# Graph convolution layer and hard-routed expert FFN with residuals, fp32

A Trainium2 kernel in raw Bass, and a series of changes to it. Each change is traced through the code, then its result is given.

`sync` streams the 8192 by 8192 `adj` through three `raw` buffers. `scalar` and `vector` sum its rows, and `vector` transposes each chunk into pieces held in `turned`, `g` or `prod` slots chosen when the program is built. `vector` normalises each strip of `x`, `tensor` projects it and `vector` scales it into `g`; `tensor` multiplies pieces in the order of `product`: phase 1 interleaves with the sums, and phase 2 reads the remaining pieces a second time. Phase 2 is a step loop in which `steps_at` places the FFN steps `message`, `flip`, `route`, `choose`, `experts` and `emit` between products on `tensor`, `vector` and `scalar`. Semaphores order the engines: `piece_turned` tells `tensor` that a piece is ready, and the `slot_free` wait on `piece_used` tells `vector` that a slot may be overwritten.

## The reference

~~~python
import numpy as np
import jax
import jax.numpy as jnp
def _softmax(x, axis=-1):
    return jax.nn.softmax(x, axis=axis)
def _gelu(x):
    return jax.nn.gelu(x, approximate=True)
def _silu(x):
    return jax.nn.silu(x)
def _sigmoid(x):
    return jax.nn.sigmoid(x)
def _layernorm(x, axis=-1, eps=1e-05):
    m = jnp.mean(x, axis=axis, keepdims=True)
    v = jnp.var(x, axis=axis, keepdims=True)
    return (x - m) / jnp.sqrt(v + eps)
def _scatter_add(tgt, idx, src, axis=0):
    return tgt.at[idx].add(src)
def _segment_sum(src, seg, n):
    return jax.ops.segment_sum(src, seg, n)
kernel_name = 'mk_adj_ffn_d1_adj_r2_e019e5'
def setup_inputs(seed: int=0):
    np.random.seed(seed)
    _w = jnp.asarray
    def _rec_inputs():
        import jax
        import jax.numpy as jnp
        _gk = jax.random.key(seed)
        x = -0.0005207 + 1.001 * jax.random.normal(jax.random.fold_in(_gk, 1), (8192, 128), jnp.float32)
        _a = jax.random.bernoulli(jax.random.fold_in(_gk, 2), 0.000488281, (8192, 8192))
        _a = jnp.logical_or(_a, jnp.swapaxes(_a, -1, -2))
        _a = jnp.logical_or(_a, jnp.eye(8192, dtype=bool))
        _af = _a.astype(jnp.float32)
        _af = _af * jax.random.uniform(jax.random.fold_in(_gk, 3), (8192, 8192), jnp.float32, 0.05, 1)
        adj = _af
        return (x, adj)
    x, adj = _rec_inputs()
    def _L0_gnn_setup():
        import jax, jax.numpy as jnp
        import numpy as np
        N = 4096
        F_IN = 128
        F_OUT = 128
        key = jax.random.key(seed)
        k1, k2, k3 = jax.random.split(key, 3)
        H = jax.random.normal(k1, (N, F_IN), dtype=jnp.float32)
        A_tilde = jax.random.uniform(k2, (N, N), dtype=jnp.float32)
        limit = np.sqrt(6.0 / (F_IN + F_OUT)).astype(np.float32)
        W = jax.random.uniform(k3, (F_IN, F_OUT), dtype=jnp.float32, minval=-limit, maxval=limit)
        return {'H': H, 'A_tilde': A_tilde, 'W': W}
    _L0_gnn_all = _L0_gnn_setup()
    _L0_gnn_in = {k: v for k, v in _L0_gnn_all.items() if k in ('W',)}
    del _L0_gnn_all
    def _L0_ffn_setup():
        import jax, jax.numpy as jnp
        import numpy as np
        B, K, D = (256, 16, 128)
        E = 32
        H = int(D * 0.25)
        key = jax.random.key(seed)
        ks = jax.random.split(key, 7)
        d_rs = D ** (-0.5)
        h_rs = H ** (-0.5)
        x = jax.random.normal(ks[0], (B, K, D), dtype=jnp.float32)
        router_w = jax.random.uniform(ks[1], (E, D), jnp.float32, -d_rs, d_rs)
        router_b = jax.random.uniform(ks[2], (E,), jnp.float32, -d_rs, d_rs)
        W1 = jax.random.uniform(ks[3], (E, D, H), jnp.float32, -h_rs, h_rs)
        b1 = jax.random.uniform(ks[4], (E, H), jnp.float32, -h_rs, h_rs)
        W2 = jax.random.uniform(ks[5], (E, H, D), jnp.float32, -d_rs, d_rs)
        b2 = jax.random.uniform(ks[6], (E, D), jnp.float32, -d_rs, d_rs)
        return {'x': x, 'router_w': router_w, 'router_b': router_b, 'W1': W1, 'b1': b1, 'W2': W2, 'b2': b2}
    _L0_ffn_all = _L0_ffn_setup()
    _L0_ffn_in = {k: v for k, v in _L0_ffn_all.items() if k in ('router_w', 'router_b', 'W1', 'b1', 'W2', 'b2')}
    del _L0_ffn_all
    return {'x': x, 'adj': adj, 'L0_gnn_W': _L0_gnn_in['W'], 'L0_ffn_router_w': _L0_ffn_in['router_w'], 'L0_ffn_router_b': _L0_ffn_in['router_b'], 'L0_ffn_W1': _L0_ffn_in['W1'], 'L0_ffn_b1': _L0_ffn_in['b1'], 'L0_ffn_W2': _L0_ffn_in['W2'], 'L0_ffn_b2': _L0_ffn_in['b2']}
def reference(x, adj, L0_gnn_W, L0_ffn_router_w, L0_ffn_router_b, L0_ffn_W1, L0_ffn_b1, L0_ffn_W2, L0_ffn_b2):
    import jax
    import jax.numpy as jnp
    def _L0_gnn_ref(H, A_tilde, W):
        import jax, jax.numpy as jnp
        import numpy as np
        N = 4096
        F_IN = 128
        F_OUT = 128
        d_inv_sqrt = jnp.sum(A_tilde, axis=1) ** (-0.5)
        A_norm = d_inv_sqrt[:, None] * A_tilde * d_inv_sqrt[None, :]
        H_next = A_norm @ H @ W
        return jax.nn.relu(H_next)
    def _L0_ffn_ref(x, router_w, router_b, W1, b1, W2, b2):
        import jax, jax.numpy as jnp
        import numpy as np
        B, K, D = (256, 16, 128)
        E = 32
        H = int(D * 0.25)
        xf = x.reshape(-1, D)
        logits = xf @ router_w.T + router_b
        idx = jnp.argmax(logits, axis=-1)
        w1t = jnp.take(W1, idx, axis=0)
        h = jnp.einsum('nd,ndh->nh', xf, w1t) + jnp.take(b1, idx, axis=0)
        h = jax.nn.relu(h)
        w2t = jnp.take(W2, idx, axis=0)
        out = jnp.einsum('nh,nhd->nd', h, w2t) + jnp.take(b2, idx, axis=0)
        out = jax.nn.relu(out)
        return out.reshape(x.shape)
    x = x + _L0_gnn_ref(_layernorm(x, axis=-1), adj, L0_gnn_W)
    x = x + _L0_ffn_ref(_layernorm(x, axis=-1)[None], L0_ffn_router_w, L0_ffn_router_b, L0_ffn_W1, L0_ffn_b1, L0_ffn_W2, L0_ffn_b2)[0]
    return x
_drawn_inputs = setup_inputs
def setup_inputs(seed=0):
    import zlib
    import numpy as np
    out = dict(_drawn_inputs(seed))
    spreads = {}
    factors = {'L0_ffn_b1': 4.286}
    for name, (base, spread) in spreads.items():
        noise = np.random.default_rng([zlib.crc32(name.encode()), seed]).standard_normal(out[name].shape)
        drawn = base * np.exp(spread * noise) if base else spread * noise
        out[name] = jnp.asarray(drawn.astype(out[name].dtype))
    for name, factor in factors.items():
        out[name] = (out[name] * factor).astype(out[name].dtype)
    return out
~~~

## The kernel

This version passes the check below.

~~~python
from contextlib import ExitStack
import concourse.bass as bass
from concourse import mybir
def gnn_ffn_kernel(nc, x, adj, gnn_w, router_w, router_b, w1, b1, w2, b2, out):
    F32, BF16 = mybir.dt.float32, mybir.dt.bfloat16
    ALU, ACT, AX = mybir.AluOpType, mybir.ActivationFunctionType, mybir.AxisListType
    N, D = x.shape
    E, _, HID = w1.shape
    P = 128
    SQ = 32
    A = B = P // SQ
    G = A * B
    ROWS = G * SQ
    STRIPS = N // ROWS
    TQ = 4
    QS = STRIPS // TQ
    HB = B // 2
    CW = HB * TQ * SQ
    KEEP = [4] * 4 + [3] * 7 + [2] * 5
    EC = P // HID
    SLICES = E // EC
    EPS = 1e-5
    BIG = 1e30
    RAW = 3
    SLOTS = 20
    SLOTS2 = 13
    BANKS1, BANKS2 = 5, 4
    ACT_GROUPS = 11
    LOOK = 10
    SLACK = 6
    LATE = 4
    def kept(s, t):
        return t <= s + KEEP[s]
    chunks1 = [(s, q, h) for s in range(STRIPS) for q in reversed(range(QS)) for h in range(2)]
    order2 = [s for s in reversed(range(STRIPS)) if not kept(s, STRIPS - 1)]
    chunks2 = [(s, q, h) for s in order2 for q in range(QS) if not kept(s, TQ * q + TQ - 1) for h in range(2)]
    chunks = chunks1 + chunks2
    def pieces_of(n):
        s, q, h = chunks[n]
        return [(s, t, h) for t in range(TQ * q, TQ * q + TQ) if kept(s, t) == (n < len(chunks1))]
    turned_order = [p for n in range(len(chunks)) for p in pieces_of(n)]
    landed = {p: i for i, p in enumerate(turned_order)}
    left = {s: [p for p in turned_order if p[0] == s and p[1] < s] for s in range(STRIPS)}
    column = {s: [(r, s, h) for r in range(s + 1) if kept(r, s) for h in range(2)] for s in range(STRIPS)}
    phase1 = [p for s in range(STRIPS) for p in left[s] + column[s]]
    phase2 = turned_order[len(phase1):]
    product = phase1 + phase2
    N1 = len(phase1)
    place = {p: i for i, p in enumerate(product)}
    def ends(part):
        found = {}
        for p in part:
            found[p[0]] = (found.get(p[0], (p,))[0], p)
        return found
    opens = {f for part in (phase1, phase2) for f, _ in ends(part).values()}
    done_1 = {s: place[l] + 1 for s, (_, l) in ends(phase1).items()}
    done_2 = {s: place[l] + 1 for s, (_, l) in ends(phase2).items()}
    closes = {l for part in (phase1, phase2) for _, l in ends(part).values()}
    before = {s: place[(left[s] + column[s])[max(0, len(left[s]) - LATE)]] for s in range(STRIPS)}
    slots = [("turned", k, len(product)) for k in range(SLOTS)]
    slots += [("g", s, before[s]) for s in range(0, STRIPS, 2)]
    slots += [("prod", s, done_1[s]) for s in range(0, STRIPS, 2)]
    slot_of, slot_free = {}, {}
    last = dict.fromkeys(slots, -1)
    reached = 0
    for i, p in enumerate(turned_order):
        while landed[product[reached]] < i:
            reached += 1
        free = [k for k in slots if place[p] < k[2] and (i < N1 or k[1] < SLOTS2)]
        k = min(free, key=lambda k: (0, k[2]) if last[k] < reached - SLACK else (1, last[k]))
        slot_of[p], slot_free[p] = k, last[k] + 1
        last[k] = place[p]
    saved_1 = {s: s + 1 for s in range(STRIPS)}
    saved_2 = {s: STRIPS + 1 + i for i, s in enumerate(order2)}
    save_at = {}
    for s in range(STRIPS):
        save_at.setdefault(max(t for t in range(STRIPS) if kept(s, t)) + 1, []).append(s)
    ffn = [s for s in range(STRIPS) if s not in order2] + order2
    start = [(len(phase2) - 1) * n // (STRIPS - 1) for n in range(STRIPS)]
    STEP = (0, 3, 5, 7, 9)
    for n, s in enumerate(ffn):
        assert s not in order2 or start[n] >= done_2[s] - 1 - N1
    steps_at = {}
    QUARTERS = 4
    for n in range(STRIPS):
        if 0 < n < STRIPS:
            steps_at.setdefault(start[n], []).append(("emit", n - 1))
        for k, d in enumerate(STEP[:4]):
            steps_at.setdefault(start[n] + d, []).append((("message", "flip", "route", "choose")[k], n))
        for c in range(QUARTERS):
            steps_at.setdefault(start[n] + STEP[4], []).append(("experts", n, c))
    end = len(phase2) - 1
    assert start[-1] == end and start[-2] + STEP[3] < end
    for i in [i for i in steps_at if i >= start[-2] + STEP[4]]:
        del steps_at[i]
    m, n = STRIPS - 2, STRIPS - 1
    steps_at[end] = [("message", n), ("experts", m, 0), ("experts", m, 1), ("flip", n), ("experts", m, 2),
                     ("route", n), ("experts", m, 3), ("choose", n), ("emit", m)]
    steps_at[end] += [("experts", n, c) for c in range(QUARTERS)] + [("emit", n)]
    steps_at[start[-2] + STEP[0]] = [("emit", m - 1), ("message", m)]
    TAIL = end + 1
    adj_v = adj.rearrange("(q g t r) c -> q t r g c", q=QS, g=G, t=TQ, r=SQ)
    x_v = x.rearrange("(q a b t r) f -> q t a r b f", q=QS, a=A, b=B, t=TQ, r=SQ)
    out_v = out.rearrange("(q a b t r) f -> q t a r b f", q=QS, a=A, b=B, t=TQ, r=SQ)
    ctx = ExitStack()
    with ctx:
        def sb(name, shape, dt=F32):
            return ctx.enter_context(nc.sbuf_tensor(name, shape, dt))
        def sem(name):
            return ctx.enter_context(nc.semaphore(name))
        raw = sb("raw", [P, RAW, G, CW])
        turned = sb("turned", [P, SLOTS, HB, ROWS])
        g = sb("g", [P, STRIPS, B, D])
        prod = sb("prod", [P, STRIPS, ROWS])
        rowscale = sb("rowscale", [P, STRIPS, B])
        root = sb("root", [P, B])
        part = sb("part", [P, 2, G, 2 * QS])
        part_q = sb("part_q", [P, G])
        ident = sb("ident", [P, P])
        quads = sb("quads", [P, A, SQ])
        eps = sb("eps", [P, 1])
        w_sb = sb("w_sb", [P, D])
        rw_nat = sb("rw_nat", [E, D])
        rw_t = sb("rw_t", [P, E])
        rb = sb("rb", [P, E])
        b1_nat = sb("b1_nat", [SLICES, P])
        b1_t = sb("b1_t", [P, SLICES])
        b2_sb = sb("b2_sb", [3 * E, D])
        b2_rest = sb("b2_rest", [3 * E, D])
        b2_part = sb("b2_part", [3 * E, 3, D], BF16)
        b2_sum = sb("b2_sum", [3 * E, D], BF16)
        off = sb("off", [E, E, HID], BF16)
        count = sb("count", [P, B, E])
        xs = sb("xs", [P, 2, B, D])
        stats = sb("stats", [P, B, 6])
        mv = sb("mv", [P, B, 2])
        rstd = sb("rstd", [P, 2, B])
        y_t1 = sb("y_t1", [P, B * P])
        best = sb("best", [P, B])
        first = sb("first", [P, B])
        def spare(k, at, size):
            return turned[:, SLOTS2 + k, :, :].rearrange("p b r -> p (b r)")[:, at:at + size]
        w1_sb = spare(0, 0, E * HID).rearrange("p (e h) -> p e h", e=E)
        w2_sb = spare(1, 0, SLICES * D).rearrange("p (c d) -> p c d", c=SLICES)
        hid = spare(2, 0, 2 * B * P).rearrange("p (k r) -> p k r", k=2)
        x1 = spare(3, 0, 2 * B * D).rearrange("p (k b d) -> p k b d", k=2, b=B)
        y_t = [y_t1[:, :], spare(4, 0, B * P)]
        y = spare(6, 0, B * D).rearrange("p (b d) -> p b d", b=B)
        hot_t = [spare(5, k * B * P // 2, B * P // 2).bitcast(BF16)[0:3 * E, :] for k in range(2)]
        logit, hit = (spare(4, B * P + k * B * E, B * E).rearrange("p (b e) -> p b e", b=B) for k in range(2))
        onehot = spare(5, B * P, 3 * B * E).rearrange("p (b k e) -> p b k e", b=B, k=3)
        def slot(p):
            kind, k, _ = slot_of[p]
            if kind == "turned":
                return turned[:, k, :, :]
            return prod[:, k:k + HB, :] if kind == "prod" else g[:, k:k + HB, :, :].rearrange("p k b d -> p k (b d)")
        banks = [ctx.enter_context(nc.psum_tensor(f"bank{i}", [P, 512], F32)) for i in range(8)]
        open_1, open_2 = banks[0:4] + banks[6:7], banks[0:4]
        pz = banks[4:6]
        po = banks[6]
        pm = banks[7]
        raw_in = [sem(f"raw_in{i}") for i in range(RAW)]
        raw_summed = sem("raw_summed")
        raw_by_act = sem("raw_by_act")
        piece_turned = sem("piece_turned")
        piece_used = sem("piece_used")
        prod_saved = sem("prod_saved")
        const_pool = sem("const_pool")
        const_dma = sem("const_dma")
        experts_in = sem("experts_in")
        const_turned = sem("const_turned")
        const_kept = sem("const_kept")
        x_in = [sem(f"x_in{i}") for i in range(2)]
        norm_var = sem("norm_var")
        norm_root = sem("norm_root")
        ln_ready = sem("ln_ready")
        ln_turned = sem("ln_turned")
        ln_t_kept = sem("ln_t_kept")
        xw_ready = sem("xw_ready")
        sums_part = sem("sums_part")
        sums_full = sem("sums_full")
        sums_root = sem("sums_root")
        g_ready = sem("g_ready")
        dve_chain = sem("dve_chain")
        b2_split = sem("b2_split")
        f_prod_turned = sem("f_prod_turned")
        f_msg = sem("f_msg")
        f_y = sem("f_y")
        f_y_turned = sem("f_y_turned")
        f_y_t = sem("f_y_t")
        f_logits = sem("f_logits")
        f_onehot = sem("f_onehot")
        f_hot_turned = sem("f_hot_turned")
        f_hot = sem("f_hot")
        f_z = sem("f_z")
        f_hid = sem("f_hid")
        f_o_part = sem("f_o_part")
        f_ffn_t = sem("f_ffn_t")
        f_out_turned = sem("f_out_turned")
        f_res = sem("f_res")
        stored = [sem(f"stored{i}") for i in range(2)]
        def as_read(bank):
            return bank[:, :].rearrange("p (a b r) -> p a b r", a=A, b=B)
        def by_share(v):
            return v.rearrange("p (b a r) -> p a b r", a=A, b=B)
        CONST_DMAS = 7
        CHUNK_IN = 16 * A
        block = ctx.enter_context(nc.Block())
        @block.sync
        def _(sp):
            for n, (s, q, h) in enumerate(chunks):
                if n >= RAW:
                    m = n - RAW
                    if pieces_of(m):
                        sp.wait_ge(piece_turned, landed[pieces_of(m)[-1]] + 1)
                    else:
                        sp.wait_ge(raw_summed, m + 1)
                    if m < len(chunks1):
                        sp.wait_ge(raw_by_act, ACT_GROUPS * (m + 1))
                for a in range(A):
                    col = (q * A + a) * 2 * CW + h * CW
                    sp.dma_start(raw[SQ * a:SQ * a + SQ, n % RAW, :, :],
                                 adj_v[s // TQ, s % TQ, :, :, col:col + CW]).then_inc(raw_in[n % RAW], 16)
        @block.gpsimd
        def _(pool):
            pool.memset(ident[:, :], 0.0).then_inc(const_pool, 1)
            pool.memset(quads[:, :, :], 0.0).then_inc(const_pool, 1)
            pool.memset(off[:, :, :], 0.0).then_inc(const_pool, 1)
            pool.memset(eps[:, :], EPS).then_inc(const_pool, 1)
            pool.wait_ge(const_pool, 4)
            pool.iota(count[:, :, :], pattern=[[0, B], [1, E]], base=-E, channel_multiplier=0,
                      allow_small_or_imprecise_dtypes=True).then_inc(const_pool, 1)
            pool.affine_select(out=ident[:, :], in_=ident[:, :], compare_op=ALU.not_equal, fill=1.0, base=0,
                               pattern=[[-1, P]], channel_multiplier=1).then_inc(const_pool, 1)
            pool.affine_select(out=off[:, :, :], in_=off[:, :, :], compare_op=ALU.is_equal, fill=-BIG, base=0,
                               pattern=[[1, E], [0, HID]], channel_multiplier=-1).then_inc(const_pool, 1)
            for a in range(A):
                pool.affine_select(out=quads[:, :, :], in_=quads[:, :, :], compare_op=ALU.not_equal, fill=1.0,
                                   base=-SQ * a, pattern=[[0, A], [-1, SQ]], channel_multiplier=1)\
                    .then_inc(const_pool, 1)
                pool.wait_ge(const_pool, 8 + a)
            def load_x(k, s):
                if 2 <= k < STRIPS + 2:
                    pool.wait_ge(ln_turned, k - 1)
                elif k >= 2:
                    pool.wait_ge(f_y, k - 1 - STRIPS)
                for a in range(A):
                    pool.dma_start(xs[SQ * a:SQ * a + SQ, k % 2, :, :], x_v[s // TQ, s % TQ, a])\
                        .then_inc(x_in[k % 2], 16)
            for s in range(STRIPS):
                load_x(s, s)
            load_x(STRIPS, ffn[0])
            pool.wait_ge(piece_used, N1)
            pool.dma_start(w1_sb, w1.rearrange("e d h -> d e h")).then_inc(experts_in, 16)
            pool.dma_start(w2_sb, w2.rearrange("(c e) h d -> (e h) c d", e=EC)).then_inc(experts_in, 16)
            for n in range(STRIPS):
                if n + 1 < STRIPS:
                    load_x(STRIPS + n + 1, ffn[n + 1])
                s = ffn[n]
                pool.wait_ge(f_res, n + 1)
                for a in range(A):
                    pool.dma_start(out_v[s // TQ, s % TQ, a], x1[SQ * a:SQ * a + SQ, n % 2, :, :])\
                        .then_inc(stored[n % 2], 16)
            for i in range(2):
                pool.wait_ge(stored[i], STRIPS // 2 * A * 16)
        @block.scalar
        def _(act):
            act.dma_start(w_sb[:, :], gnn_w).then_inc(const_dma, 16)
            act.dma_start(rw_nat[:, :], router_w).then_inc(const_dma, 16)
            act.dma_start(b1_nat[:, :], b1.rearrange("(c e) h -> c (e h)", e=EC)).then_inc(const_dma, 16)
            for k in range(3):
                act.dma_start(b2_sb[E * k:E * k + E, :], b2).then_inc(const_dma, 16)
            act.dma_start(rb[:, :], router_b.rearrange("(o e) -> o e", o=1).broadcast_to((P, E)))\
                .then_inc(const_dma, 16)
            act.wait_ge(const_turned, 1)
            nc.scalar.activation(rw_t[:, :], pm[:, 0:E], ACT.Copy)
            nc.scalar.activation(b1_t[:, :], pm[:, E:E + SLICES], ACT.Copy).then_inc(const_kept, 1)
            act.wait_ge(const_pool, 4)
            def norm_root_(k):
                act.wait_ge(norm_var, k + 1)
                if k >= 2:
                    act.wait_ge(ln_ready if k <= STRIPS else f_y,
                                k - 1 if k <= STRIPS else k - 1 - STRIPS)
                nc.scalar.activation(rstd[:, k % 2, :], mv[:, :, 1], ACT.Sqrt, bias=eps[:, 0:1])\
                    .then_inc(norm_root, 1)
            def turned_ln(s):
                act.wait_ge(ln_turned, s + 1)
                if s >= 1:
                    act.wait_ge(xw_ready, s)
                nc.scalar.activation(y_t[0], pz[0][:, :], ACT.Copy).then_inc(ln_t_kept, 1)
            def save(s):
                act.wait_ge(piece_used, done_1[s])
                nc.scalar.activation(by_share(prod[:, s, :]), as_read(open_1[s % BANKS1]), ACT.Copy).then_inc(prod_saved, 1)
            discard = [pm[:, i * CW:i * CW + CW] for i in range(2)]
            act.wait_ge(const_kept, 1)
            norm_root_(0)
            for n, (s, q, h) in enumerate(chunks1):
                act.wait_ge(raw_in[n % RAW], CHUNK_IN * (n // RAW + 1))
                if h == 0 and q == QS - 1 and s >= 2:
                    act.wait_ge(sums_part, s - 1)
                for i in range(ACT_GROUPS):
                    k = ACT_GROUPS * n + i
                    if k >= 2:
                        act.wait_ge(raw_by_act, k - 1)
                    nc.scalar.activation(discard[k % 2], raw[:, n % RAW, i, :], ACT.Copy,
                                         accum_out=part[:, s % 2, i, 2 * q + h:2 * q + h + 1])\
                        .then_inc(raw_by_act, 1)
                if h == 1 and q == QS - 1 and s + 1 < STRIPS:
                    norm_root_(s + 1)
                if h == 0 and q == 1:
                    turned_ln(s)
                    for r in save_at.get(s, []):
                        save(r)
                if h == 1 and q == 0:
                    act.wait_ge(sums_full, s + 1)
                    for a in range(A):
                        ins = nc.scalar.activation(root[SQ * a:SQ * a + SQ, :],
                                                   pz[0][SQ * a:SQ * a + SQ, B * a:B * a + B], ACT.Sqrt)
                    ins.then_inc(sums_root, 1)
            for r in save_at[STRIPS]:
                save(r)
            def message(n):
                s = ffn[n]
                act.wait_ge(f_prod_turned, n + 1)
                if n >= 2:
                    act.wait_ge(stored[n % 2], n // 2 * A * 16)
                for b in range(B):
                    ins = nc.scalar.activation(x1[:, n % 2, b, :], pm[:, b * D:b * D + D], ACT.Relu,
                                               scale=rowscale[:, s, b:b + 1])
                ins.then_inc(f_msg, 1)
                norm_root_(STRIPS + n)
            def flip(n):
                act.wait_ge(f_y_turned, n + 1)
                nc.scalar.activation(y_t[n % 2], pm[:, :], ACT.Copy).then_inc(f_y_t, 1)
            def choose(n):
                act.wait_ge(f_hot_turned, n + 1)
                nc.scalar.activation(hot_t[n % 2], pm[0:3 * E, :], ACT.Copy).then_inc(f_hot, 1)
            def experts(n, quarter):
                for c in range(2 * quarter, 2 * quarter + 2):
                    k = SLICES * n + c
                    act.wait_ge(f_z, k + 1)
                    if k >= 2:
                        act.wait_ge(f_o_part, k - 1)
                    nc.scalar.activation(hid[:, k % 2, :], pz[(c + 1) % 2][:, :], ACT.Relu, bias=b1_t[:, c:c + 1])\
                        .then_inc(f_hid, 1)
                if quarter == QUARTERS - 1:
                    act.wait_ge(f_o_part, SLICES * (n + 1))
                    nc.scalar.activation(prod[:, ffn[n], :], po[:, :], ACT.Relu).then_inc(f_ffn_t, 1)
            for i in range(TAIL):
                for what, *n in steps_at.get(i, []):
                    if what == "message":
                        message(*n)
                    elif what == "flip":
                        flip(*n)
                    elif what == "choose":
                        choose(*n)
                    elif what == "experts":
                        experts(*n)
        @block.vector
        def _(dve):
            links = [0]
            def chain(ins):
                links[0] += 1
                ins.then_inc(dve_chain, 1)
                dve.wait_ge(dve_chain, links[0])
            def layer_norm(k, src, dst, done):
                for b in range(B):
                    ins = nc.vector.bn_stats(stats[:, b, :], src[:, b, :])
                chain(ins)
                for b in range(B):
                    ins = nc.vector.bn_aggr(mv[:, b, :], stats[:, b, :])
                ins.then_inc(norm_var, 1)
                dve.wait_ge(norm_root, k + 1)
                chain(nc.vector.reciprocal(rstd[:, k % 2, :], rstd[:, k % 2, :]))
                for b in range(B):
                    ins = nc.vector.tensor_scalar(dst[:, b, :], src[:, b, :], mv[:, b, 0:1], rstd[:, k % 2, b:b + 1],
                                                  ALU.subtract, ALU.mult)
                ins.then_inc(done, 1)
            def norm_x(s):
                dve.wait_ge(x_in[s % 2], 64 * (s // 2 + 1))
                layer_norm(s, xs[:, s % 2, :, :], xs[:, s % 2, :, :], ln_ready)
            def turn(n):
                for p in pieces_of(n):
                    if slot_free[p] > 0:
                        dve.wait_ge(piece_used, slot_free[p])
                    src = raw[:, n % RAW, :, :].rearrange("p g (b t c) -> p g b t c", b=HB, t=TQ)
                    dst = slot(p).rearrange("p b (g r) -> p g b r", r=SQ)
                    nc.vector.transpose(dst, src[:, :, :, p[1] % TQ, :]).then_inc(piece_turned, 1)
            def finish_sums(s):
                dve.wait_ge(sums_root, s + 1)
                chain(nc.vector.reciprocal(rowscale[:, s, :], root[:, :]))
                dve.wait_ge(xw_ready, s + 1)
                nc.vector.tensor_tensor(g[:, s, :, :], pz[1][:, :].rearrange("p (b f) -> p b f", b=B),
                                        rowscale[:, s, :].unsqueeze(2).broadcast_to((P, B, D)),
                                        ALU.mult).then_inc(g_ready, 1)
            dve.wait_ge(const_dma, 16 * CONST_DMAS)
            chain(nc.vector.tensor_copy(b2_part[:, 0, :], b2_sb[:, :]))
            chain(nc.vector.tensor_tensor(b2_rest[:, :], b2_sb[:, :], b2_part[:, 0, :], ALU.subtract))
            chain(nc.vector.tensor_copy(b2_part[:, 1, :], b2_rest[:, :]))
            chain(nc.vector.tensor_tensor(b2_rest[:, :], b2_rest[:, :], b2_part[:, 1, :], ALU.subtract))
            chain(nc.vector.tensor_copy(b2_part[:, 2, :], b2_rest[:, :]))
            for k in range(3):
                ins = nc.vector.tensor_copy(b2_sum[E * k:E * k + E, :], b2_part[E * k:E * k + E, k, :])
            ins.then_inc(b2_split, 1)
            norm_x(0)
            for n, (s, q, h) in enumerate(chunks1):
                dve.wait_ge(raw_in[n % RAW], CHUNK_IN * (n // RAW + 1))
                nc.vector.tensor_reduce(part[:, s % 2, ACT_GROUPS:G, 2 * q + h], raw[:, n % RAW, ACT_GROUPS:G, :],
                                        AX.X, ALU.add).then_inc(raw_summed, 1)
                if h == 1 and q == 0:
                    dve.wait_ge(raw_summed, n + 1)
                    dve.wait_ge(raw_by_act, ACT_GROUPS * (n + 1))
                    if s >= 1:
                        dve.wait_ge(sums_full, s)
                    nc.vector.tensor_reduce(part_q[:, :], part[:, s % 2, :, :], AX.X, ALU.add)\
                        .then_inc(sums_part, 1)
                turn(n)
                if h == 1 and q == 0:
                    finish_sums(s)
                if h == 1 and q == QS - 1 and s + 1 < STRIPS:
                    norm_x(s + 1)
            def turn_chunk(n):
                dve.wait_ge(raw_in[n % RAW], CHUNK_IN * (n // RAW + 1))
                turn(n)
            def merge(s):
                dve.wait_ge(piece_used, done_2[s])
                dve.wait_ge(prod_saved, STRIPS)
                nc.vector.tensor_tensor(by_share(prod[:, s, :]), as_read(open_2[s % BANKS2]),
                                        by_share(prod[:, s, :]), ALU.add).then_inc(prod_saved, 1)
            def message(n):
                k = STRIPS + n
                dve.wait_ge(x_in[k % 2], 64 * (k // 2 + 1))
                dve.wait_ge(f_msg, n + 1)
                chain(nc.vector.tensor_tensor(x1[:, n % 2, :, :], xs[:, k % 2, :, :], x1[:, n % 2, :, :], ALU.add))
                if n >= 1:
                    dve.wait_ge(f_y_turned, n)
                layer_norm(k, x1[:, n % 2, :, :], y, f_y)
            def route(n):
                def wide(v):
                    return v.unsqueeze(2).broadcast_to((P, B, E))
                dve.wait_ge(f_logits, n + 1)
                chain(nc.vector.tensor_tensor(logit[:, :, :], pm[:, 0:B * E].rearrange("p (b e) -> p b e", b=B),
                                              rb[:, :].unsqueeze(1).broadcast_to((P, B, E)), ALU.add))
                chain(nc.vector.tensor_reduce(best[:, :], logit[:, :, :], AX.X, ALU.max))
                chain(nc.vector.tensor_tensor(hit[:, :, :], logit[:, :, :], wide(best[:, :]), ALU.is_equal))
                chain(nc.vector.tensor_tensor(hit[:, :, :], hit[:, :, :], count[:, :, :], ALU.mult))
                chain(nc.vector.tensor_reduce(first[:, :], hit[:, :, :], AX.X, ALU.min))
                if n >= 1:
                    dve.wait_ge(f_hot_turned, n)
                nc.vector.tensor_tensor(onehot, count[:, :, :].unsqueeze(2).broadcast_to((P, B, 3, E)),
                                        first[:, :].unsqueeze(2).unsqueeze(3).broadcast_to((P, B, 3, E)),
                                        ALU.is_equal)\
                    .then_inc(f_onehot, 1)
            def emit(n):
                dve.wait_ge(f_out_turned, n + 1)
                nc.vector.tensor_tensor(x1[:, n % 2, :, :], pz[0][:, :].rearrange("p (b f) -> p b f", b=B),
                                        x1[:, n % 2, :, :], ALU.add).then_inc(f_res, 1)
            todo = list(range(len(chunks1), len(chunks)))
            for i in range(TAIL):
                while todo and landed[pieces_of(todo[0])[-1]] - N1 < i + LOOK:
                    turn_chunk(todo.pop(0))
                if i < len(phase2) and phase2[i] in closes:
                    merge(phase2[i][0])
                for what, *n in steps_at.get(i, []):
                    if what == "message":
                        message(*n)
                    elif what == "route":
                        route(*n)
                    elif what == "emit":
                        emit(*n)
        @block.tensor
        def _(pe):
            pe.wait_ge(const_pool, 11)
            pe.wait_ge(const_dma, 16 * CONST_DMAS)
            nc.tensor.transpose(pm[:, 0:E], rw_nat[:, :], ident[0:E, 0:E])
            nc.tensor.transpose(pm[:, E:E + SLICES], b1_nat[:, :], ident[0:SLICES, 0:SLICES])\
                .then_inc(const_turned, 1)
            pe.wait_ge(const_kept, 1)
            def multiply(p):
                s, t, h = p
                pe.wait_ge(piece_turned, landed[p] + 1)
                if place[p] < N1:
                    bank = open_1[s % BANKS1]
                    if p in opens and s >= BANKS1:
                        pe.wait_ge(prod_saved, saved_1[s - BANKS1])
                else:
                    bank = open_2[s % BANKS2]
                    if p in opens:
                        earlier = [saved_2[r] for r in order2 if r % BANKS2 == s % BANKS2 and r > s]
                        pe.wait_ge(prod_saved, max(earlier, default=STRIPS))
                for b in range(HB):
                    ins = nc.tensor.matmul(bank[:, :], g[:, t, HB * h + b, :], slot(p)[:, b, :],
                                           start=(b == 0 and p in opens), stop=(b == HB - 1 and p in closes))
                ins.then_inc(piece_used, 1)
            def turn_ln(s):
                pe.wait_ge(ln_ready, s + 1)
                if s >= 1:
                    pe.wait_ge(sums_root, s)
                for b in range(B):
                    ins = nc.tensor.transpose(pz[0][:, b * P:b * P + P], xs[:, s % 2, b, :], ident[:, :])
                ins.then_inc(ln_turned, 1)
            def times_w(s):
                pe.wait_ge(ln_t_kept, s + 1)
                if s >= 1:
                    pe.wait_ge(g_ready, s)
                for b in range(B):
                    ins = nc.tensor.matmul(pz[1][:, b * D:b * D + D], y_t[0][:, b * P:b * P + P], w_sb[:, :],
                                           start=True, stop=True)
                ins.then_inc(xw_ready, 1)
            def sum_quads(s):
                pe.wait_ge(sums_part, s + 1)
                nc.tensor.matmul(pz[0][:, 0:G], quads[:, :, :], part_q[:, :], start=True, stop=True)\
                    .then_inc(sums_full, 1)
            turn_ln(0)
            for s in range(STRIPS):
                late = max(0, len(left[s]) - LATE)
                for p in left[s][:late]:
                    multiply(p)
                times_w(s)
                sum_quads(s)
                for p in left[s][late:]:
                    multiply(p)
                pe.wait_ge(g_ready, s + 1)
                for p in column[s]:
                    multiply(p)
                if s + 1 < STRIPS:
                    turn_ln(s + 1)
            def message(n):
                s = ffn[n]
                pe.wait_ge(prod_saved, saved_2.get(s, STRIPS))
                if n >= 1:
                    pe.wait_ge(f_hot, n)
                for b in range(B):
                    ins = nc.tensor.transpose(pm[:, b * D:b * D + D], prod[:, s, b * P:b * P + P], ident[:, :])
                ins.then_inc(f_prod_turned, 1)
            def flip(n):
                pe.wait_ge(f_y, n + 1)
                pe.wait_ge(f_msg, n + 1)
                for b in range(B):
                    ins = nc.tensor.transpose(pm[:, b * P:b * P + P], y[:, b, :], ident[:, :])
                ins.then_inc(f_y_turned, 1)
            def route(n):
                pe.wait_ge(f_y_t, n + 1)
                for b in range(B):
                    ins = nc.tensor.matmul(pm[:, b * E:b * E + E], y_t[n % 2][:, b * P:b * P + P], rw_t[:, :],
                                           start=True, stop=True)
                ins.then_inc(f_logits, 1)
            def choose(n):
                pe.wait_ge(f_onehot, n + 1)
                for b in range(B):
                    ins = nc.tensor.transpose(pm[0:3 * E, b * P:b * P + P], onehot[:, b, :, :], ident[:, :])
                ins.then_inc(f_hot_turned, 1)
            def experts(n, quarter):
                def hidden(c):
                    k = SLICES * n + c
                    if k == 0:
                        pe.wait_ge(experts_in, 32)
                    if c == 0:
                        pe.wait_ge(f_hot, n + 1)
                    if c == 1 and n >= 1:
                        pe.wait_ge(f_res, n)
                    if k >= 2:
                        pe.wait_ge(f_hid, k - 1)
                    bank = pz[(c + 1) % 2]
                    nc.tensor.matmul(bank[:, :], w1_sb[:, EC * c:EC * c + EC, :], y_t[n % 2],
                                     start=True, stop=False)
                    nc.tensor.matmul(bank[:, :], off[:, EC * c:EC * c + EC, :], hot_t[n % 2][0:E, :],
                                     start=False, stop=True).then_inc(f_z, 1)
                def output(c):
                    k = SLICES * n + c
                    if c == 0:
                        if n == 0:
                            pe.wait_ge(b2_split, 1)
                        else:
                            pe.wait_ge(f_ffn_t, n)
                        nc.tensor.matmul(po[:, :], b2_sum[:, :], hot_t[n % 2], start=True, stop=False)
                    pe.wait_ge(f_hid, k + 1)
                    nc.tensor.matmul(po[:, :], w2_sb[:, c, :], hid[:, k % 2, :], start=False,
                                     stop=(c == SLICES - 1)).then_inc(f_o_part, 1)
                for c in range(2 * quarter, 2 * quarter + 2):
                    hidden(c)
                    if c > 0:
                        output(c - 1)
                if quarter == QUARTERS - 1:
                    output(SLICES - 1)
            def emit(n):
                pe.wait_ge(f_ffn_t, n + 1)
                for b in range(B):
                    ins = nc.tensor.transpose(pz[0][:, b * P:b * P + P], prod[:, ffn[n], b * P:b * P + P], ident[:, :])
                ins.then_inc(f_out_turned, 1)
            for i in range(TAIL):
                if i < len(phase2):
                    multiply(phase2[i])
                for what, *n in steps_at.get(i, []):
                    {"message": message, "flip": flip, "route": route, "choose": choose,
                     "experts": experts, "emit": emit}[what](*n)
_INS = ["x", "adj", "L0_gnn_W", "L0_ffn_router_w", "L0_ffn_router_b", "L0_ffn_W1", "L0_ffn_b1", "L0_ffn_W2",
        "L0_ffn_b2"]
def kernel(**inputs):
    import numpy as np
    import concourse.bacc as bacc
    from concourse.bass_utils import run_bass_kernel_spmd
    nc = bacc.Bacc("TRN2", target_bir_lowering=False, num_devices=1)
    arrays, args = {}, []
    for name in _INS:
        a = np.ascontiguousarray(inputs[name])
        arrays[f"in_{name}"] = a
        args.append(nc.dram_tensor(f"in_{name}", a.shape, mybir.dt.from_np(a.dtype), kind="ExternalInput").ap())
    shape = arrays["in_x"].shape
    args.append(nc.dram_tensor("out_0", shape, mybir.dt.float32, kind="ExternalOutput").ap())
    gnn_ffn_kernel(nc, *args)
    r = run_bass_kernel_spmd(nc, [arrays], core_ids=[0])
    return r.results[0]["out_0"]
~~~

## The check

Each version is built for the chip and then run in the instruction-level simulator with its race detector on. The run must end, and the outputs must be finite and agree with the reference within bounds. A version can fail by a data race (a PSUM bank conflict among them), a semaphore race, a deadlock, NaN or inf, wrong values, a read of memory that it has not written, or a refusal by the build. The simulator fills memory that was never written with NaN and refuses most reads of bytes that still belong to an earlier tile.

## Change 1, to the kernel above

~~~diff
--- before.py
+++ after.py
@@ -27,7 +27,7 @@
     BANKS1, BANKS2 = 5, 4
     ACT_GROUPS = 11
     LOOK = 10
-    SLACK = 6
+    SLACK = 5
     LATE = 4
     def kept(s, t):
         return t <= s + KEEP[s]
@@ -64,7 +64,7 @@
     last = dict.fromkeys(slots, -1)
     reached = 0
     for i, p in enumerate(turned_order):
-        while landed[product[reached]] < i:
+        while landed[product[reached]] < i and (i >= N1 or product[reached][1] < p[0]):
             reached += 1
         free = [k for k in slots if place[p] < k[2] and (i < N1 or k[1] < SLOTS2)]
         k = min(free, key=lambda k: (0, k[2]) if last[k] < reached - SLACK else (1, last[k]))
~~~

The change lowers `SLACK` from 6 to 5 and, for phase-1 pieces, stops `reached` at the first product whose column strip is not below the strip being turned. Two things are to be checked: whether each phase-1 `slot_free` wait names a product `tensor` can run before `finish_sums` raises `g_ready`, and whether each phase-2 `piece_used` wait can be met before `route` raises `f_onehot` for `choose`.

While strip `s` is turned, `reached` stops at the first product of column `s` or the first unturned one, so all below it are earlier columns or `left[s]`. For `s >= 4` the four left pieces behind `sum_quads(s)` form the last chunk, and `sums_part` is raised before its `turn`. Pieces of columns `s` onward peak at 28 in strips 3 and 4, where at least 30 slots are open. The phase-1 waits hold.

In phase 2 `N1` is 360, products follow turning order, and the thirteen open slots share one `k[2]`. `min` takes the lowest slot outside the last five used, so six rotate and, from piece 11 on, piece j waits for product j-6. Chunks end at 0, 1, 3, 5, 7, 9, 12, 15, 19, 23, and piece 24 is a chunk alone.

At i = 15, 24 < 15 + `LOOK`, so `vector` turns piece 24 and waits for `piece_used` 379. `start[1]` is 10: after product 17, at 378, `tensor` enters `choose(1)` and waits for `f_onehot` 2. `route(1)` raises it at i = 15 too, behind that turn. Neither engine can move.

Verdict: it deadlocks.

Result: the version deadlocked.

~~~text
DeadlockException: Deadlock detected!
simulate(): machine quiescent with 31 timeline(s) still parked — deadlock:
  Core 0: PE waits for DVE, DVE waits for PE.
  Core 0: PE is stuck at I-8944 (Matmult, kernel.py:551): f_onehot (Sem133) is 1 and must be >= 2. DVE I-
~~~

## Change 2, to the kernel above

~~~diff
--- before.py
+++ after.py
@@ -27,7 +27,7 @@
     BANKS1, BANKS2 = 5, 4
     ACT_GROUPS = 11
     LOOK = 10
-    SLACK = 6
+    SLACK = 2
     LATE = 4
     def kept(s, t):
         return t <= s + KEEP[s]
@@ -64,7 +64,7 @@
     last = dict.fromkeys(slots, -1)
     reached = 0
     for i, p in enumerate(turned_order):
-        while landed[product[reached]] < i:
+        while landed[product[reached]] < i and (i >= N1 or product[reached][1] < p[0]):
             reached += 1
         free = [k for k in slots if place[p] < k[2] and (i < N1 or k[1] < SLOTS2)]
         k = min(free, key=lambda k: (0, k[2]) if last[k] < reached - SLACK else (1, last[k]))
~~~

The change lowers `SLACK` from 6 to 2 and holds `reached`, while phase-1 pieces are placed, below products of the current strip's own column. Two things are to be checked: whether the `piece_used` count awaited in `turn_chunk` is reachable by `tensor` without a `vector` step later in program order, and whether the phase-1 waits in `turn` avoid left products held behind `sum_quads` and its `sums_part` wait.

`N1` is 360, and in phase 2 pieces are multiplied in the order they are turned. Only `turned` slots 0 to 12 pass both tests of `free`, and all share one `k[2]`, so `min` takes the lowest slot not used by the last two pieces. From piece 3 on three slots rotate: piece 7 takes the slot of piece 4, and its `slot_free` is 365.

Strips 12, 11 and 10 give chunks ending at pieces 0, 1, 3, 5, 7 and 9. At i = 0, under `LOOK` 10, `vector` has to turn all ten before `message(0)`. `tensor` runs products 0 to 3, which brings `piece_used` to 364, then waits in `flip(0)` for `f_y` 1. `message(0)` raises `f_y`, behind the turn of piece 7, which waits for product 4, which is behind `flip(0)`. The circle is closed.

In phase 1, for `s >= 4`, the left products behind `sum_quads(s)` are the last chunk's four pieces. `sums_part` is raised before that chunk's `turn`, and `reached` does not pass those products until then. That place holds.

Verdict: it deadlocks.

Result: the version deadlocked.

~~~text
DeadlockException: Deadlock detected!
simulate(): machine quiescent with 6 timeline(s) still parked — deadlock:
  Core 0: DVE waits for PE, PE waits for DVE.
  Core 0: DVE is stuck at I-6519 (StreamTranspose, kernel.py:388): piece_used (Sem106) is 364 and must be >= 365. PE I-8827 (Matmult, kernel.py:492) would add 1, but comes 6 instructions after I-8820, where PE is stuck; 147 more instructions would add to it.
  Core 0: PE is stuck at I-8820 (EventSemaphore, just before kernel.py:540): f_y (Sem129) is 0 and must be >= 1. DVE I-6544 (TensorScalarPtr, kernel.py:376) would add 1, but comes 18 instructions after I-6519, where DVE is stuck; 15 more instructions would add to it.
[cut]
~~~

## Change 3, to the kernel above

~~~diff
--- before.py
+++ after.py
@@ -27,7 +27,7 @@
     BANKS1, BANKS2 = 5, 4
     ACT_GROUPS = 11
     LOOK = 10
-    SLACK = 6
+    SLACK = 4
     LATE = 4
     def kept(s, t):
         return t <= s + KEEP[s]
@@ -64,10 +64,10 @@
     last = dict.fromkeys(slots, -1)
     reached = 0
     for i, p in enumerate(turned_order):
-        while landed[product[reached]] < i:
+        while i < N1 and landed[product[reached]] < i and product[reached][1] < p[0]:
             reached += 1
         free = [k for k in slots if place[p] < k[2] and (i < N1 or k[1] < SLOTS2)]
-        k = min(free, key=lambda k: (0, k[2]) if last[k] < reached - SLACK else (1, last[k]))
+        k = min(free, key=lambda k: (0, k[2]) if i < N1 and last[k] < reached - SLACK else (1, last[k]))
         slot_of[p], slot_free[p] = k, last[k] + 1
         last[k] = place[p]
     saved_1 = {s: s + 1 for s in range(STRIPS)}
~~~

The change sets `SLACK` to 4, bounds `reached` by the current strip in phase 1, and gives each phase-2 piece the allowed slot with the smallest `last`. Two things are to be checked: whether the phase-1 waits on `slot_free` name only products that can finish before `g_ready` for that strip, and whether thirteen slots in that order keep `turn_chunk` under `LOOK` from waiting on products behind `f_onehot`.

`reached` passes only products already turned and of a column below `p[0]`: earlier columns, whose `g_ready` is raised, and `left[s]`, which `tensor` runs before its wait for `g_ready` of `s`. For `s >= 4` the left pieces behind `sum_quads(s)` form the last chunk, and `sums_part` precedes its `turn`. In strips 1 to 3 some come in the chunk before it, but at least 34 slots are open there, so some slot has a smaller `last`: `SLACK` keeps the late products out of the first branch of the key, and the second takes the smallest. Pieces of columns `s` onward number at most 28 up to strip 4, then 26, 24 and 22 in strips 5 to 7, against at least 30, 28, 28 and 26 open slots. Later strips have at most 20 including the piece itself, against 20 `turned` slots. Some open slot thus always has `last` below `reached`, and both branches of the key choose one.

In phase 2 every key is `(1, last[k])`, so the thirteen slots are taken least recently used first. Pieces 0 to 12 wait only for phase-1 products, at most `piece_used` 360. Piece j from 13 on waits for product j-13.

At step i `turn_chunk` goes no further than piece i+9, which needs product i-4. The `tensor` steps before that product have index i-5 or less, and the `vector` calls they wait for precede this turn.

Verdict: it passes the check.

Result: the version passed the check.

## Change 4, on top of change 3

~~~diff
--- before.py
+++ after.py
@@ -16,7 +16,7 @@
     QS = STRIPS // TQ
     HB = B // 2
     CW = HB * TQ * SQ
-    KEEP = [4] * 4 + [3] * 7 + [2] * 5
+    KEEP = [4] * 4 + [3] * 5 + [2] * 7
     EC = P // HID
     SLICES = E // EC
     EPS = 1e-5
@@ -27,7 +27,7 @@
     BANKS1, BANKS2 = 5, 4
     ACT_GROUPS = 11
     LOOK = 10
-    SLACK = 4
+    SLACK = 6
     LATE = 4
     def kept(s, t):
         return t <= s + KEEP[s]
~~~

The change sets `KEEP` to 3 for strips 4 to 8 and 2 from strip 9 on, moving pieces into phase 2, and raises `SLACK` to 6. Two things are to be checked: whether `save_at` still saves strips in the order `saved_1` counts, before their `open_1` banks and `prod` slots are reused, and whether each `start[n]` comes no earlier than `done_2` requires.

The last kept columns of strips 0 to 12 are now 4, 5, 6, 7, 7, 8, 9, 10, 11, 11, 12, 13, 14, and 15 for the rest. `save_at` therefore places strips 0 to 15 in ascending order, so save `s` brings `prod_saved` to `saved_1[s]`. No `KEEP` exceeds 4, so save `s - 5` stands at strip `s` or earlier, and the opener of strip `s` waits for it before it reuses one of five `open_1` banks. A piece in a `prod` slot has `place[p] < done_1[k]`, and `save` waits for that count. Both reuses are ordered.

`SLACK` at 6 narrows only the phase-1 preference; columns `s` onward still peak at 28 pieces against 30 open slots, and otherwise `min` takes the smallest `last`. In phase 2 piece j from 13 on still waits for product j-13.

Phase 2 has 156 products. Strips 12 to 0 close at indices 1, 5, 11, 19, 27, 37, 49, 63, 79, 95, 113, 133, 155, while `start[3]` to `start[15]` are 31, 41, 51, 62, 72, 82, 93, 103, 113, 124, 134, 144, 155. Only strip 0 is equal, and at 155 `merge(0)` and the last product precede the steps.

Verdict: it passes the check.

Result: the version passed the check.

## Change 5, on top of change 3

~~~diff
--- before.py
+++ after.py
@@ -16,7 +16,7 @@
     QS = STRIPS // TQ
     HB = B // 2
     CW = HB * TQ * SQ
-    KEEP = [4] * 4 + [3] * 7 + [2] * 5
+    KEEP = [4] * 6 + [3] * 4 + [2] * 6
     EC = P // HID
     SLICES = E // EC
     EPS = 1e-5
@@ -64,10 +64,10 @@
     last = dict.fromkeys(slots, -1)
     reached = 0
     for i, p in enumerate(turned_order):
-        while i < N1 and landed[product[reached]] < i and product[reached][1] < p[0]:
+        while landed[product[reached]] < i and (i >= N1 or product[reached][1] < p[0]):
             reached += 1
         free = [k for k in slots if place[p] < k[2] and (i < N1 or k[1] < SLOTS2)]
-        k = min(free, key=lambda k: (0, k[2]) if i < N1 and last[k] < reached - SLACK else (1, last[k]))
+        k = min(free, key=lambda k: (0, k[2]) if last[k] < reached - SLACK else (1, last[k]))
         slot_of[p], slot_free[p] = k, last[k] + 1
         last[k] = place[p]
     saved_1 = {s: s + 1 for s in range(STRIPS)}
~~~

The change keeps four further column strips for strips 4 and 5 and two for strip 10, and restores the `SLACK` test and moving `reached` in phase 2, with `SLACK` at 4. Two things are to be checked: whether phase-1 slots suffice so that no `turn` awaits a product needing a later turn, and whether phase-2 `piece_used` waits are met without the `f_onehot` that `route` raises afterwards.

`reached` in phase 1 stays at turned products of columns below `p[0]`. With the new `KEEP`, pieces of columns `s` onward peak at 30 in strips 4 and 5. The tightest turns are pieces (4, 7, 1) and (5, 7, 1): 29 such pieces are held, and 20 `turned`, 4 `g` and 6 `prod` slots are open. One slot below `reached` is left, so the phase-1 waits can be met.

Phase 2 has 150 pieces and `N1` is 362. The version it starts from took the smallest `last`; here `min` takes the lowest slot outside the last four used, since `k[2]` is equal for all thirteen. Five slots rotate, and piece 13 waits for product 8, that is `piece_used` 371.

Chunks of strips 12 to 9 end at pieces 0, 1, 3, 5, 8, 11, 14 and 17. At i = 5, 14 < 5 + `LOOK`, so `vector` has to turn pieces 12 to 14 before `route(0)`. `tensor` runs product 7, which brings the count to 370, then waits in `choose(0)` for `f_onehot` 1. `route(0)` raises it after piece 13, which waits for product 8, which is behind `choose(0)`.

Verdict: it deadlocks.

Result: the version deadlocked.

~~~text
DeadlockException: Deadlock detected!
simulate(): machine quiescent with 34 timeline(s) still parked — deadlock:
  core 0 I-1179: parked on SemWait { wait: SyncWait { sync_type: semaphore, id: 141, ant_name: Some("f_res"), wait_mode: sem_ge_imm, wait_value: Some(1), wait_reg: None }, receive_overhead_ns: 8 }
  core 0 I-4516: parked on SemWait { wait: SyncWait { sync_type: semaphore, id: 134, ant_name: Some("f_hot_turned"), wait_mode: sem_ge_imm, wait_value: Some(1), wait_reg: None }, receive_overhead_ns: 8 }
  core 0 I-4518: parked on DeviceAcquire { device: Engine { engine: Activation, component: WAIT_STAGE }, role: OTHER, parts: DeviceParts { mask: 65535, mode: 0 } }
  core 0 I-4520: parked on DeviceAcquire { device: Engine { engine: Activation, component: WAIT_STAGE }, role: OTHER, parts: DeviceParts { mask: 65535, mode: 0 } }
[cut]
~~~
